# A change to a kernel

A Trainium2 kernel in raw Bass. Each change is traced through the code before it is run; then its result is given, and at the end why.

## The inputs

The reference program's inputs, by name, type and shape:

~~~text
L0_attn_x: float32 [2, 1024, 512]
L0_attn_Wq: float32 [512, 512]
L0_attn_bq: float32 [512]
L0_attn_Wk: float32 [128, 512]
L0_attn_bk: float32 [128]
L0_attn_Wv: float32 [128, 512]
L0_attn_bv: float32 [128]
L0_attn_Wo: float32 [512, 512]
L0_attn_bo: float32 [512]
L0_ffn_gate_w: float32 [1408, 512]
L0_ffn_up_w: float32 [1408, 512]
L0_ffn_down_w: float32 [512, 1408]
L0_ffn_gate_s: float32 [1408]
L0_ffn_up_s: float32 [1408]
L0_ffn_down_s: float32 [512]
~~~

## The kernel

This version passes the check below. Parts that the changes do not touch are left out, as marked.

~~~python
import itertools
from contextlib import ExitStack
import numpy as np
import concourse.bass as bass
import concourse.mybir as mybir
F32 = mybir.dt.float32
F32R = mybir.dt.float32r
BF16 = mybir.dt.bfloat16
ALU = mybir.AluOpType
ACT = mybir.ActivationFunctionType
AX = mybir.AxisListType
B, T, D = 2, 1024, 512
NKV, HD, F = 8, 16, 1408
KT = D // 128
FI = F // 128
NG = B * NKV
LEAD = 4
NP_ = 8
QPART = (0, 1, 0)
KPART = (0, 0, 1)
NC_ = 16 * len(KPART)
class Count:
    def __init__(self, sem):
        self.sem, self.v = sem, 0
    def add(self, n=1):
        self.v += n
        return (self, self.v)
    def now(self):
        return (self, self.v)
class Queue:
    def __init__(self):
        self.items, self.seen = [], {}
        self.exact, self.full = None, None
    def wait(self, *points):
        for c, v in points:
            if v > self.seen.get(c, 0):
                self.seen[c] = v
                self.items.append(lambda e, c=c, v=v: e.wait_ge(c.sem, v))
    def do(self, fn, c=None, n=1):
        if c is None:
            self.items.append(fn)
            return None
        self.items.append(lambda e: fn(e).then_inc(c.sem, n))
        return c.add(n)
    def run(self, e, flag):
        for f in self.items:
            f(e)
        low_bits = e.value_load(flag)
        with e.If(low_bits > 0):
            for f in self.full:
                f(e)
        with e.Else():
            for f in self.exact:
                f(e)
def post_ln_layer(nc, xT_d, x_d, wqk_d, wv_d, bqk_d, bv_d, wo_d, bo_d, wf_d, gs_d, us_d, ds_d,
                  cos_d, sin_d, id_d, sw_d, out_d):
    mscr = nc.dram_tensor("mscr", [2, 2, 4, 512], F32, kind="Internal").ap()
    pscr = nc.dram_tensor("pscr", [2 * 5, 2, 128, 1024], F32, kind="Internal").ap()
    vscr = nc.dram_tensor("vscr", [8, 256, 1024], F32, kind="Internal").ap()
    rscr = nc.dram_tensor("rscr", [8, 8, 1024], F32, kind="Internal").ap()
    with ExitStack() as ctx:
        def sb(name, shape, dt=F32):
            return ctx.enter_context(nc.sbuf_tensor(name, shape, dt))
        counts = []
        def count(name):
            counts.append(Count(ctx.enter_context(nc.semaphore(name))))
            return counts[-1]
        wo = sb("wo", [128, KT, 512])
        x1a = sb("x1a", [128, 8, 512])
        x1b = sb("x1b", [128, 8, 512])
        ds = sb("ds", [128, 512])
        bv = sb("bv", [128, 128])
        bqk = sb("bqk", [128, 5])
        gs = sb("gs", [128, FI])
        us = sb("us", [128, FI])
        ident = sb("ident", [128, 128])
        half = sb("half", [128, 8])
        st = sb("st", [128, 4, 6])
        mv = sb("mv", [128, 4, 2])
        ve = sb("ve", [128, 2, 4])
        nmx = sb("nmx", [128, 2, 16])
        msp = sb("msp", [128, 32], F32R)
        mrow = sb("mrow", [128, 2, 32])
        dn = sb("dn", [128, 64])
        rn = sb("rn", [128, 64])
        lowb = sb("lowb", [128, 1])
        ones = sb("ones", [128, 1])
        flag = sb("flag", [1, 1], mybir.dt.int32)
        base_a = nc.sbuf_base
        A = sb("A", [128, 17152])
        wqk = A[:, 0:2560].rearrange("p (m k c) -> p m k c", m=5, k=KT)
        wv = A[:, 2560:3072].rearrange("p (k c) -> p k c", k=KT)
        xT = A[:, 3072:7168].rearrange("p (h k t) -> p h k t", h=2, k=KT)
        cosT = A[:, 7168:8192]
        sinT = A[:, 8192:9216]
        qraw = [A[:, 9216 + 1024 * i:10240 + 1024 * i] for i in range(2)]
        qrots = [A[:, 11264 + 1024 * i:12288 + 1024 * i] for i in range(2)]
        bo = A[:, 13312:13824]
        swap = A[:, 13824:13952]
        wf = A[:, 0:16896].rearrange("p (i j c) -> p i j c", i=FI, j=3)
        NB_ = 9216 + 512 * NP_ + 2208 + 1024 + 6144 + 1024
        base = nc.sbuf_base
        Bn = sb("Bn", [128, NB_])
        def at(name, off, shape, dt=F32):
            return nc.alloc_sbuf_tensor_at(name, shape, dt, offset=base + off)
        o = 0
        Qt, Kt = [], []
        for i in range(3):
            Qt.append(at(f"Qt{i}", 4 * o, [128, 2, 1024], F32R))
            Kt.append(at(f"Kt{i}", 4 * o + 8192, [128, 1024], F32R))
            o += 3072
        Pb = [Bn[:, o + 512 * i:o + 512 * i + 512] for i in range(NP_)]
# ... lines 113 to 119 left out
        AT = [Bn[:, o + 1024 * i:o + 1024 * i + 1024] for i in range(6)]
        o += 6144
        RB = Bn[:, o:o + 1024]
        o += 1024
        assert o == NB_
        PSA = ctx.enter_context(nc.psum_tensor("PSA", [128, 4, 512], F32))
        PS2 = ctx.enter_context(nc.psum_tensor("PS2", [128, 3, 512], F32))
        PV = ctx.enter_context(nc.psum_tensor("PV", [128, 512], F32))
        sp, pe, act, dve, pool = (Queue() for _ in range(5))
        def load(dst, src, name, q=sp):
            c = count(name)
            return q.do(lambda e: e.dma_start(dst, src), c, 16)
        r_wqk = [None] * 5
        r_xT = [[None, None], [None, None]]
        r_xT[0][0] = load(xT[:, 0], xT_d[0, 0], "l_xT0")
        r_wqk[4] = load(wqk[:, 4], wqk_d[:, 4], "l_wk", act)
        r_xT[0][1] = load(xT[:, 1], xT_d[0, 1], "l_xT1")
        r_bqk = load(bqk[:, :], bqk_d, "l_bqk", act)
        r_wqk[0] = load(wqk[:, 0], wqk_d[:, 0], "l_wq0")
        r_swap = load(swap, sw_d, "l_swap", act)
        r_sin = load(sinT, sin_d, "l_sin")
        r_cos = load(cosT, cos_d, "l_cos")
        r_wv = load(wv, wv_d, "l_wv")
        r_bv = load(bv[:, :], bv_d, "l_bv")
        for m in (1, 2, 3):
            r_wqk[m] = load(wqk[:, m], wqk_d[:, m], f"l_wq{m}")
        r_id = load(ident[:, :], id_d, "l_id2")
        r_late = {}
        def load_late(*names):
            where = {"wo": (wo[:, :, :], wo_d), "bo": (bo, bo_d), "ds": (ds[:, :], ds_d), "gs": (gs[:, :], gs_d),
                     "us": (us[:, :], us_d)}
            for nm in names:
                r_late[nm] = load(*where[nm], f"l_{nm}")
        def load_x(b, part):
            t = slice(2 * part, 2 * part + 2)
            r_late[f"x{b}{part}"] = load(x1[b][:, t, :], x_d[b][:, t, :], f"l_x{b}{part}")
# ... lines 156 to 166 left out
        def add_bo(b):
            pool.wait(r_late["bo"])
            for t in range(8):
                pool.wait(r_late[f"x{b}{t // 2}"])
                v = pool.do(lambda e, t=t: e.tensor_tensor(x1[b][:, t, :], x1[b][:, t, :], bo, ALU.add), c_xb)
            r_xb.append(v)
        c_fill = count("c_fill")
        c_rel = [count("c_rel0"), count("c_rel1")]
        ring = [1]
        def slot():
            s = 1 - ring[0]
            ring[0] = s
            pe.wait(c_rel[s].now())
            return s, PSA[:, 2 * s:2 * s + 2, :]
        c_ev = count("c_ev")
        c_rot = [count(f"c_rot{i}") for i in range(2)]
        c_rp = count("c_rp")
        c_hm = count("c_hm")
# ... lines 185 to 187 left out
        qn = [0]
        free_raw = [(), ()]
        c_parts = [count(f"c_parts{i}") for i in range(2)]
        r_parts = {}
        last_xT = {}
        r_idle = []
        def product(ps, b, m, h, k, c):
            pe.wait(r_wqk[m], r_xT[b][h])
            last_xT[b] = pe.do(lambda e: e.matmul(ps, wqk[:, m, k, :], xT[:, h, k, :], start=(k == 0), stop=(k == KT - 1)),
                               c)
            return last_xT[b]
        def project(b, m, idle=False):
            s, ps = (None, PS2[:, 0:2, :]) if idle else slot()
            if idle:
                pe.wait(r_idle[-1])
            for h in range(2):
                for k in range(KT):
                    r = product(ps[:, h, :], b, m, h, k, c_fill if (h, k) == (1, KT - 1) else None)
                    if idle and (h, k) != (1, KT - 1):
                        yield
            i = qn[0] % 2
            qn[0] += 1
            raw, qrot = qraw[i], qrots[i]
            act.wait(r, r_bqk, *free_raw[i])
            r_ev = act.do(lambda e: e.activation(raw.rearrange("p (a t) -> p a t", a=2), ps, ACT.Identity,
                                                 bias=bqk[:, m:m + 1]), c_ev if idle else c_rel[s])
            if idle:
                r_idle.append(r_ev)
            sp.wait(r_ev)
            sp.do(lambda e: e.dma_start(qrot[0:64, :], raw[64:128, :]), c_rot[i], 16)
            r_rot = sp.do(lambda e: e.dma_start(qrot[64:128, :], raw[0:64, :]), c_rot[i], 16)
            pool.wait(r_ev, r_rot, r_cos, r_sin)
            pool.do(lambda e: e.tensor_tensor(raw, raw, cosT, ALU.mult), c_rpp)
            r = pool.do(lambda e: e.tensor_tensor(qrot, qrot, sinT, ALU.mult), c_rpp)
            pool.wait(r)
            r = pool.do(lambda e: e.tensor_tensor(raw, raw, qrot, ALU.add), c_rpp)
            yield
            act.wait(r)
            r = act.do(lambda e: e.copy(qrot.bitcast(F32R), raw), c_hm)
            pool.wait(r)
            r = pool.do(lambda e: e.tensor_tensor(raw, raw, qrot, ALU.subtract), c_rpp)
            yield
            sp.wait(r)
            write_parts(b, m, i)
        def write_parts(b, m, i):
            for a, part in enumerate((qrots[i], qraw[i])):
                r_parts[b, m] = sp.do(lambda e, a=a, part=part: e.dma_start(pscr[5 * b + m, a], part), c_parts[i], 16)
            free_raw[i] = (r_parts[b, m],)
        c_swp = count("c_swp")
        c_cs = count("c_cs")
        c_lo = count("c_lo")
        def turn_pairs(i, h, bank, r_ev):
            cols = slice(512 * h, 512 * h + 512)
            raw, qrot, cos, sin = (x[:, cols] for x in (qraw[i], qrots[i], cosT, sinT))
            pe.wait(r_ev, r_swap)
            r_sw = pe.do(lambda e: e.matmul(bank, swap, raw, start=True, stop=True), c_swp)
            pool.wait(r_ev, r_sw, r_cos)
            r_c = pool.do(lambda e: e.tensor_tensor(raw, raw, cos, ALU.mult), c_cs)
            dve.wait(r_sw, r_sin)
            r_free = dve.do(lambda e: e.tensor_tensor(qrot, bank, sin, ALU.mult), c_rp)
            dve.wait(r_free, r_c)
            r = dve.do(lambda e: e.tensor_tensor(raw, raw, qrot, ALU.add), c_rp)
            act.wait(r)
            r_hi = act.do(lambda e: e.copy(qrot.bitcast(F32R), raw), c_hm)
            dve.wait(r_hi)
            r_lo = dve.do(lambda e: e.tensor_tensor(raw, raw, qrot, ALU.subtract), c_lo)
            return r_hi, r_lo, r_free
        def values(b, idle=False):
            s, ps = (None, PS2[:, 0:2, :]) if idle else slot()
            if idle:
                pe.wait(r_idle[-1])
            pe.wait(r_wv)
            for t in range(8):
                pe.wait(r_xT[b][t // 4])
                for k in range(KT):
                    last = t == 7 and k == KT - 1
                    r = pe.do(lambda e, t=t, k=k: e.matmul(
                        ps[:, t // 4, 128 * (t % 4):128 * (t % 4) + 128],
                        xT[:, t // 4, k, 128 * (t % 4):128 * (t % 4) + 128], wv[:, k, :],
                        start=(k == 0), stop=(k == KT - 1)), c_fill if last else None)
                if idle and t < 7:
                    yield
            last_xT[b] = r
            dve.wait(r, r_bv, r_cst)
            for h in range(2):
                v = dve.do(lambda e, h=h: e.tensor_tensor(
                    Vp[:, b, 4 * h:4 * h + 4, :, 0:HD],
                    ps[:, h, :].rearrange("p (t v c) -> p t v c", t=4, v=NKV),
                    bv[:, :].rearrange("p (o v c) -> p o v c", o=1, v=NKV).to_broadcast([128, 4, NKV, HD]),
                    ALU.add), c_v if idle or h == 0 else c_rel[s])
            r_vp[b] = v
            if idle:
                r_idle.append(v)
            yield
        r_vp = {}
        c_mr = [count(f"c_mr{i}") for i in range(3)]
        r_s2last = {}
        r_rep = {}
        def gather(n):
            b, kv = divmod(n, NKV)
            i = n % 3
            if n >= 3:
                sp.wait(r_s2last[n - 3])
            sp.wait(r_parts[b, 4])
            h0 = 4 * (kv % 2)
            ks = pscr[5 * b + 4].rearrange("a (r h) t -> a r h t", h=8)[:, :, kv, :]
            qs = pscr[5 * b + kv // 2].rearrange("a (r h) t -> a r h t", h=8)
            for p in (0, 64):
                for j in range(3):
                    sp.do(lambda e, p=p, j=j: e.dma_start(
                        Kt[i][p + 16 * j:p + 16 * j + 16, :].bitcast(F32), ks[KPART[j]]), c_rep[i], 16)
            sp.wait(r_parts[b, kv // 2])
            for p in (0, 64):
                h = h0 + p // 32
                for j in range(3):
                    v = sp.do(lambda e, p=p, h=h, j=j: e.dma_start(
                        Qt[i][p + 16 * j:p + 16 * j + 16, :, :].bitcast(F32), qs[QPART[j], :, h:h + 2, :]),
                        c_rep[i], 16)
            r_rep[n, 0] = r_rep[n, 1] = v
        c_rep0 = [count(f"c_rep0{h}") for h in range(2)]
        def gather_k0(r_hi, r_lo):
            for q, part, j, r in ((sp, 0, 0, r_hi), (act, 0, 1, r_hi), (sp, 1, 2, r_lo)):
                q.wait(r)
                src = (qrots, qraw)[part][0][0:128:8, :]
                for p in (0, 64):
                    free = q.do(lambda e, p=p, j=j, src=src: e.dma_start(
                        Kt[0][p + 16 * j:p + 16 * j + 16, :].bitcast(F32), src), c_rep0[0], 16)
            return free
        def gather_q0(qh, r_hi, r_lo):
            cols = slice(512 * qh, 512 * qh + 512)
            for part, j, r in ((0, 0, r_hi), (0, 2, r_hi), (1, 1, r_lo)):
                for g in range(4):
                    q = act if qh == 0 and g >= 2 else sp
                    q.wait(r)
                    p = 64 * (g // 2) + 16 * j
                    v = q.do(lambda e, p=p, g=g, part=part: e.dma_start(
                        Qt[0][p:p + 16, g % 2, cols].bitcast(F32), (qrots, qraw)[part][1][g:128:8, cols]),
                        c_rep0[qh], 16)
            r_rep[0, qh] = v
        c_mx = count("c_mx")
        c_ms = count("c_ms")
        c_md = [count(f"c_md{i}") for i in range(2)]
        r_mr = {}
        def maxima(n, g, qt):
            i = n % 3
            s, ps = slot()
            pe.wait(r_rep[n, qt // 4])
            for h in range(2):
                p = 64 * (g // 2)
                r = pe.do(lambda e, h=h, p=p: e.matmul(
                    ps[:, h, :], Qt[i][p:p + NC_, g % 2, 128 * qt:128 * qt + 128],
                    Kt[i][p:p + NC_, 512 * h:512 * h + 512], start=True, stop=True),
                          c_fill if h == 1 else None)
                if h == 0:
                    yield
            dve.wait(r)
            hh = 2 * n + qt // 4
            if hh >= 2:
                dve.wait(r_msp[hh - 2])
            c0 = 4 * g + qt % 4
            r_mxs[hh, s] = dve.do(lambda e: e.tensor_reduce(nmx[:, hh % 2, c0:c0 + 1], ps, AX.XY, ALU.max,
                                                            negate=True), c_rel[s])
        r_mxs = {}
        r_msp = {}
        def turn_max(hh):
# ... lines 353 to 366 left out
            if hh >= 2:
                sp.wait(r_mr[hh - 2])
            out = mscr[hh % 2].rearrange("a g (t b c) -> b (a g t) c", t=4, b=4)
            r_mw[hh] = sp.do(lambda e: e.dma_start(out, mrow[:, hh % 2, :]), c_md[hh % 2], 16)
# ... lines 371 to 394 left out
        r_den = {}
        def scores(n, qh, kt, g):
            i = n % 3
            c = s2n[0]
            s2n[0] += 1
            pe.wait(r_exp[c - 3] if c >= 3 else r_idle[-1])
            pe.wait(r_mr[2 * n + qh], r_rep[n, qh])
            rows = slice(64 * (g // 2), 64 * (g // 2) + NC_ + 2)
            r = pe.do(lambda e: e.matmul(PS2[:, c % 3, :], Kt[i][rows, 128 * kt:128 * kt + 128],
                                         Qt[i][rows, g % 2, 512 * qh:512 * qh + 512], start=True, stop=True), c_s2)
            r_s2last[n] = r
            act.wait(r)
            if c >= NP_:
                act.wait(r_pv[(c - NP_) // 4])
            r_exp[c] = act.do(lambda e: e.activation(Pb[c % NP_], PS2[:, c % 3, :], ACT.Exp, scale=0.25), c_exp)
        def weigh(u):
            n, w = divmod(u, 16)
            qh, kt = divmod(w, 8)
            b, kv = divmod(n, NKV)
            if kt == 0:
                pe.wait(r_vp[b])
                if u >= 8:
                    pe.wait(r_pve[2 * n + qh - 1])
            for g in range(4):
                c = 4 * u + g
# ... lines 420 to 426 left out
            if kt == 7:
                finish(n, qh, r)
        def finish(n, qh, r):
            b, kv = divmod(n, NKV)
            h = 2 * n + qh
# ... lines 432 to 443 left out
        def regroup(kc):
            sp.wait(*r_num[4 * kc + 2], *r_num[4 * kc + 3])
            if kc >= 1:
                sp.wait(r_recip[kc - 1])
            src = vscr[kc].rearrange("(h r) t -> h r t", r=32)
            r = sp.do(lambda e: e.dma_start(dn[:, :], src[:, 16, :].rearrange("h (a c) -> h a c", c=64)), c_dr, 16)
            dve_later.append((kc, r))
            if kc >= 6:
                sp.wait(r_pj[0])
            r_nr[kc] = sp.do(lambda e: e.dma_start(AT[kc % 6], src[:, 0:16, :]), c_nr[kc % 2], 16)
# ... lines 454 to 480 left out
        r_x1 = {}
        def normalise(dst, src, r_src, done, then):
            n = len(src)
            dve.wait(*r_src, *last_ln)
# ... lines 485 to 518 left out
        def whole(*gens):
            for g in gens:
                for _ in g:
                    pass
        def spread(gen, n, w, gaps):
            blocks.setdefault((n, w), []).append(gen)
            u = 16 * n + w
            for gap in gaps:
                u += gap
                background.setdefault(divmod(u, 16), []).append(lambda: next(gen, None))
        blocks = {}
        cur = [0]
        background = {}
        def put(n, w, f):
            background.setdefault((n, w), []).append(f)
        pe.wait(r_v1)
        for _ in range(3):
            pe.do(lambda e: e.matmul(PV[:, :], Vflat[:, 0:128], Vflat[:, 0:512], start=True, stop=True))
        banks = [slot()[1], slot()[1]]
        def fill(i, h, ks=range(KT)):
            m = (4, 0)[i]
            for k in ks:
                r = product(banks[i][:, h, :], 0, m, h, k, c_fill if k == KT - 1 else None)
            if ks[-1] < KT - 1:
                return None
            act.wait(r, r_bqk)
            return act.do(lambda e: e.activation(qraw[i][:, 512 * h:512 * h + 512], banks[i][:, h, :], ACT.Identity,
                                                 bias=bqk[:, m:m + 1]), c_ev if h == 0 else c_rel[i])
        qn[0] = 2
        r_k = [fill(0, 0), fill(0, 1)]
        r_part = [turn_pairs(0, h, PS2[:, h, :], r_k[h]) for h in range(2)]
        r_q = [fill(1, 0)]
        fill(1, 1, range(1))
        gather_k0(*r_part[1][0:2])
        r_part.append(turn_pairs(1, 0, PS2[:, 2, :], r_q[0]))
        gather_q0(0, *r_part[2][0:2])
        r_q.append(fill(1, 1, range(1, KT)))
        r_part.append(turn_pairs(1, 1, PV[:, :], r_q[1]))
        r_idle.append(r_part[3][2])
        vals, second = values(0, True), project(0, 1, True)
        next(vals)
        gather_q0(1, *r_part[3][0:2])
        for i, m in enumerate((4, 0)):
            sp.wait(r_part[2 * i + 1][1])
            write_parts(0, m, i)
            free_raw[i] += (c_rep0[0].now(), c_rep0[1].now())
        gather(1)
        stream = [(n, qt, g) for n in range(NG) for qh in range(2) for qt in range(4 * qh, 4 * qh + 4)
                  for g in (2, 0, 3, 1)]
        def steps():
            for k, (n, qt, g) in enumerate(stream):
                yield from maxima(n, g, qt)
                if k % 16 == 15:
                    turn_max(k // 16)
                yield
        halves = steps()
        def advance(k):
            for _ in range(k):
                next(halves, None)
        fine = itertools.chain(vals, second)
        for k in range(8):
            advance(4)
            next(fine, None)
        for k in range(LEAD):
            advance(4)
            next(fine, None)
        for _ in range(16 - 1 - 8 - LEAD):
            next(fine, None)
        put(0, 2, lambda: next(second, None))
        put(0, 4, lambda: next(second, None))
        put(0, 0, lambda: load_late("wo", "bo", "ds", "gs", "us"))
        for part in range(4):
            put(part // 2, 8 * (part % 2), lambda part=part: load_x(0, part))
            put(2 + part // 2, 8 * (part % 2), lambda part=part: load_x(1, part))
        put(1, 10, lambda: add_bo(0))
        put(3, 10, lambda: add_bo(1))
        spread(project(0, 2), 0, 9, (6, 2))
        spread(project(0, 3), 1, 10, (6, 2))
        def load_b1():
            sp.wait(last_xT[0])
            for h in range(2):
                r_xT[1][h] = load(xT[:, h], xT_d[1, h], f"l_xTb{h}")
        put(4, 0, load_b1)
        spread(project(1, 4), 4, 8, (6, 2))
        spread(project(1, 0), 5, 4, (6, 2))
        spread(values(1), 6, 14, ())
        for m in (1, 2, 3):
            spread(project(1, m), 2 * m + 5 - m // 2, 2, (6, 2))
        r_w = {}
        def load_ffn(i):
            sp.wait(last_xT[1])
            if i >= 4:
                sp.wait(r_parts[1, 2], r_parts[1, 3], r_xb[1])
            r_w[i] = load(wf[:, i], wf_d[:, i], f"l_wf{i}")
# ... lines 613 to 617 left out
        def add_low(i):
            low = wf[:, i].rearrange("p j c -> p (j c)").bitcast(U16).rearrange("p (j c two) -> p j c two", j=3, two=2)
            pool.wait(r_w[i])
            if i == 0:
                pool.wait(r_pj[0])
            for j in range(3):
                pool.wait(*r_low[-1:])
                dst = lowsum if (i, j) == (0, 0) else lowf
                r_low.append(pool.do(lambda e, j=j, dst=dst: e.tensor_copy(dst, low[:, j, :, 0]), c_low))
                if dst is lowf:
                    pool.wait(r_low[-1])
                    r_low.append(pool.do(lambda e: e.tensor_tensor(lowsum, lowsum, lowf, ALU.add), c_low))
        def low_bits():
            dve.wait(r_low[-1])
            r = dve.do(lambda e: e.tensor_reduce(lowb[:, :], lowsum, AX.X, ALU.max), c_flag)
            r_low.append(r)
            yield
            s, ps = slot()
            pe.wait(r, r_cst)
            r = pe.do(lambda e: e.matmul(ps[0:1, 0, 0:1], lowb[:, :], ones[:, :], start=True, stop=True), c_fill)
            dve.wait(r)
            r = dve.do(lambda e: e.tensor_scalar(flag[:, :], ps[0:1, 0, 0:1], 0.0, None, ALU.is_gt), c_rel[s])
            for q in (sp, pe, act, dve, pool):
                q.wait(r)
            yield
        for t2 in range(4):
            spread(out_project(0, t2), 9, 3 + 2 * t2, (1,))
        for n in range(NG):
            if n + 2 < NG:
                put(n, {0: 10, 6: 5}.get(n, 3), lambda n=n: gather(n + 2))
        for i in range(FI):
            w = 11 * 16 + 14 + i if i < 4 else 12 * 16 + 13 + 2 * (i - 4)
            put(w // 16, w % 16, lambda i=i: load_ffn(i))
            w = 12 * 16 + 4 + 3 * i
            put(w // 16, w % 16, lambda i=i: add_low(i))
# ... lines 653 to 655 left out
        U = 16 * NG
        SPLIT = U - 13
        def unit(u, fill=None):
            if u < U:
                n, w = divmod(u, 16)
# ... lines 661 to 693 left out
        c_wr = [[count(f"c_wr{i}_{p}") for p in range(2)] for i in range(FI)]
        def bank(t):
            return PS2[:, t, :] if t < 3 else PV[:, :]
        sg = [at("sg0", 8192, [128, 512])[:, :], at("sg1", 28672, [128, 512])[:, :]]
# ... lines 698 to 705 left out
        hTf = [at(f"hTf{i}", 30720 + 2048 * i, [128, 512])[:, :] for i in range(3)]
        def copy_weights(i, part, *waits):
            sp.wait(r_w[i], *waits)
            for j in ((0, 1), (2,))[part]:
                r_wr[i, part] = sp.do(lambda e, j=j: e.dma_start(wr[i][j][:, :].bitcast(F32), wf[:, i, j]),
                                      c_wr[i][part], 16)
        r_wr = {}
        free_b = []
        def feed_forward(exact):
# ... lines 715 to 831 left out
            def down(tb, i):
                q = tb * FI + i
                if i == 0:
                    pe.wait(*([r_exp[4 * U - 1], r_pve[2 * NG - 1]] if tb == 0 else r_zf[tb - 1]))
                    if exact and tb == 0:
                        pe.wait(r_bank[2])
                for t in range(4):
                    r = down_tile(tb, i, t, c_dn if t == 3 else None)
                r_dn[q] = r
# ... lines 841 to 869 left out
                def scale(t):
                    dve.wait(got[t], *r_zd[t // 2])
                    r = dve.do(lambda e: e.tensor_tensor(zz[t], bank(t), ds[:, :], ALU.mult), c_z)
                    q, c = (dve, c_z) if t == 3 else (pool, c_za)
                    q.wait(r)
                    r_add[t] = q.do(lambda e: e.tensor_tensor(zz[t], zz[t], x1[1][:, 4 + t, :], ALU.add), c)
                def measure(t):
                    dve.wait(r_add[t])
                    r = dve.do(lambda e: e.bn_stats(st[:, t, :], zz[t]), c_st)
                    dve.wait(r)
                    r = dve.do(lambda e: e.bn_aggr(mv[:, t, :], st[:, t, :]), c_st)
                    pool.wait(r)
                    r = pool.do(lambda e: e.tensor_scalar(ve[:, 0, t:t + 1], mv[:, t, 1:2], 1e-5, None, ALU.add), c_ve)
                    pool.wait(r)
                    r_pow[t] = pool.do(lambda e: e.tensor_tensor(ve[:, 1, t:t + 1], ve[:, 0, t:t + 1],
                                                                 half[:, 0:1], ALU.pow), c_ve)
                def store(t):
                    dve.wait(r_pow[t])
                    r = dve.do(lambda e: e.tensor_scalar(zz[t], zz[t], mv[:, t, 0:1], ve[:, 1, t:t + 1],
                                                         ALU.subtract, ALU.mult), c_o)
                    sp.wait(r)
                    t0 = 512 * 3 + 128 * t
                    sp.do(lambda e: e.dma_start(out_d[t0:t0 + 128, :], zz[t]), c_out[t // 2], 16)
# ... lines 893 to 924 left out
            OP = 5 if exact else 3
# ... lines 926 to 955 left out
            last_norm()
            sp.wait(*(c.now() for c in (*c_out, *c_num, *c_md, *c_parts, c_rw)))
        queues = (sp, pe, act, dve, pool)
        for i, waits in enumerate(((r_s2last[NG - 2],), (r_s2last[NG - 2], r_pv[8 * 16 - 1]), (r_pj[0],), ())):
            copy_weights(i, 0, *waits, *((r_low[-1],) if i == 3 else ()))
            if 1 <= i < 3:
                copy_weights(i, 1, *((r_low[-1],) if i == 2 else ()))
        common = [q.items for q in queues]
        before = [c.v for c in counts], [dict(q.seen) for q in queues], ring[0], list(last_ln), s2n[0]
# ... lines 965 to 980 left out
        def _(e):
            sp.run(e, flag[0:1, 0:1])
        @block.tensor
        def _(e):
            pe.run(e, flag[0:1, 0:1])
        @block.scalar
        def _(e):
            act.run(e, flag[0:1, 0:1])
        @block.vector
        def _(e):
            dve.run(e, flag[0:1, 0:1])
        @block.gpsimd
        def _(e):
            pool.run(e, flag[0:1, 0:1])
def kernel(**inputs):
    import concourse.bacc as bacc
    from concourse.bass_utils import run_bass_kernel_spmd
    g = {k: np.asarray(v) for k, v in inputs.items()}
    x = g["L0_attn_x"]
    perm = np.array([16 * h + 8 * a + d for a in range(2) for d in range(8) for h in range(8)])
    wqk = np.concatenate([g["L0_attn_Wq"].reshape(4, 128, D)[:, perm], g["L0_attn_Wk"][perm][None]])
    bqk = np.concatenate([g["L0_attn_bq"].reshape(4, 128)[:, perm], g["L0_attn_bk"][perm][None]])
    rows = lambda v, n=128: np.ascontiguousarray(np.broadcast_to(v[None, :], (n, v.shape[0])))
    inv = (np.float32(1) / np.power(np.float32(10000), np.arange(0, 16, 2, dtype=np.float32) / np.float32(16)))
    ang = (inv.astype(np.float32)[:, None] * np.arange(T, dtype=np.float32)[None]).astype(np.float64)
    cos, sin = np.cos(ang).astype(np.float32), np.sin(ang).astype(np.float32)
    cosT = np.concatenate([np.repeat(cos, 8, 0)] * 2)
    sinT = np.concatenate([np.repeat(-sin, 8, 0), np.repeat(sin, 8, 0)])
    wgu = lambda w: w.reshape(FI, 128, KT, 128).transpose(3, 0, 2, 1).reshape(128, FI, 512)
    arrays = {
        "xT": x.transpose(0, 2, 1).reshape(B, KT, 128, 2, 512).transpose(0, 3, 2, 1, 4),
        "x": x.reshape(B, 8, 128, D).transpose(0, 2, 1, 3),
        "wqk": wqk.reshape(5, 128, KT, 128).transpose(3, 0, 2, 1),
        "wv": g["L0_attn_Wv"].reshape(128, KT, 128).transpose(2, 1, 0),
        "bqk": bqk.T,
        "bv": rows(g["L0_attn_bv"]),
        "wo": g["L0_attn_Wo"].T.reshape(KT, 128, D).transpose(1, 0, 2),
        "bo": rows(g["L0_attn_bo"]),
        "wf": np.stack([wgu(g["L0_ffn_gate_w"]), wgu(g["L0_ffn_up_w"]),
                        g["L0_ffn_down_w"].reshape(D, FI, 128).transpose(2, 1, 0)], 2),
        "gs": g["L0_ffn_gate_s"].reshape(FI, 128).T,
        "us": g["L0_ffn_up_s"].reshape(FI, 128).T,
        "ds": rows(g["L0_ffn_down_s"]),
        "cosT": cosT,
        "sinT": sinT,
        "ident": np.eye(128, dtype=np.float32),
        "swap": np.roll(np.eye(128, dtype=np.float32), 64, 0),
    }
    arrays = {f"in_{k}": np.ascontiguousarray(v) for k, v in arrays.items()}
    nc = bacc.Bacc("TRN2", target_bir_lowering=False, num_devices=1)
    args = [nc.dram_tensor(k, v.shape, mybir.dt.from_np(v.dtype), kind="ExternalInput").ap()
            for k, v in arrays.items()]
    out = nc.dram_tensor("out_dram", (B * T, D), F32, kind="ExternalOutput").ap()
    post_ln_layer(nc, *args, out)
    r = run_bass_kernel_spmd(nc, [arrays], core_ids=[0])
    return r.results[0]["out_dram"].reshape(B, T, D)
~~~

## The check

Each version is built for the chip and then run in the instruction-level simulator with its race detector on. The run must end, and the outputs must be finite and agree with the reference within bounds. A version can fail by a data race, a semaphore race, a deadlock, NaN or inf, wrong values, a read of memory that it has not written, or a refusal by the build. The simulator fills memory that was never written with NaN and refuses most reads of bytes that still belong to an earlier tile.

## Change 1, to the kernel above

~~~diff
--- before.py
+++ after.py
@@ -1,4 +1,3 @@
-import itertools
 from contextlib import ExitStack
 import numpy as np
 import concourse.bass as bass
@@ -53,7 +52,7 @@
             for f in self.exact:
                 f(e)
 def post_ln_layer(nc, xT_d, x_d, wqk_d, wv_d, bqk_d, bv_d, wo_d, bo_d, wf_d, gs_d, us_d, ds_d,
-                  cos_d, sin_d, id_d, sw_d, out_d):
+                  cos_d, sin_d, id_d, sw_d, sel_d, out_d):
     mscr = nc.dram_tensor("mscr", [2, 2, 4, 512], F32, kind="Internal").ap()
     pscr = nc.dram_tensor("pscr", [2 * 5, 2, 128, 1024], F32, kind="Internal").ap()
     vscr = nc.dram_tensor("vscr", [8, 256, 1024], F32, kind="Internal").ap()
@@ -85,7 +84,7 @@
         rn = sb("rn", [128, 64])
         lowb = sb("lowb", [128, 1])
         ones = sb("ones", [128, 1])
-        flag = sb("flag", [1, 1], mybir.dt.int32)
+        flag = sb("flag", [1, 8], mybir.dt.int32)
         base_a = nc.sbuf_base
         A = sb("A", [128, 17152])
         wqk = A[:, 0:2560].rearrange("p (m k c) -> p m k c", m=5, k=KT)
@@ -97,12 +96,17 @@
         qrots = [A[:, 11264 + 1024 * i:12288 + 1024 * i] for i in range(2)]
         bo = A[:, 13312:13824]
         swap = A[:, 13824:13952]
+        sel_in = A[:, 13952:14720]
+        rcos = [A[:, 15488 + 512 * i:16000 + 512 * i] for i in range(3)]
         wf = A[:, 0:16896].rearrange("p (i j c) -> p i j c", i=FI, j=3)
         NB_ = 9216 + 512 * NP_ + 2208 + 1024 + 6144 + 1024
         base = nc.sbuf_base
         Bn = sb("Bn", [128, NB_])
         def at(name, off, shape, dt=F32):
             return nc.alloc_sbuf_tensor_at(name, shape, dt, offset=base + off)
+        sel = at("sel", base_a - base + 4 * 14720, [128, 6, 128], F32R)
+        hi_r = [at(f"hi_r{i}", base_a - base + 4 * (11264 + 1024 * i), [128, 1024], F32R) for i in range(2)]
+        lo_r = [at(f"lo_r{i}", base_a - base + 4 * (9216 + 1024 * i), [128, 1024], F32R) for i in range(2)]
         o = 0
         Qt, Kt = [], []
         for i in range(3):
@@ -137,6 +141,7 @@
         r_bqk = load(bqk[:, :], bqk_d, "l_bqk", act)
         r_wqk[0] = load(wqk[:, 0], wqk_d[:, 0], "l_wq0")
         r_swap = load(swap, sw_d, "l_swap", act)
+        r_sel = load(sel_in.rearrange("p (m c) -> p m c", m=6), sel_d, "l_sel", act)
         r_sin = load(sinT, sin_d, "l_sin")
         r_cos = load(cosT, cos_d, "l_cos")
         r_wv = load(wv, wv_d, "l_wv")
@@ -196,23 +201,30 @@
             last_xT[b] = pe.do(lambda e: e.matmul(ps, wqk[:, m, k, :], xT[:, h, k, :], start=(k == 0), stop=(k == KT - 1)),
                                c)
             return last_xT[b]
-        def project(b, m, idle=False):
-            s, ps = (None, PS2[:, 0:2, :]) if idle else slot()
-            if idle:
-                pe.wait(r_idle[-1])
+        def project(b, m, banks=None, after=()):
+            if banks is None:
+                s, ps = slot()
+                banks = [ps[:, h, :] for h in range(2)]
+            else:
+                s = None
+                pe.wait(*after)
             for h in range(2):
                 for k in range(KT):
-                    r = product(ps[:, h, :], b, m, h, k, c_fill if (h, k) == (1, KT - 1) else None)
-                    if idle and (h, k) != (1, KT - 1):
+                    r = product(banks[h], b, m, h, k, c_fill if (h, k) == (1, KT - 1) else None)
+                    if s is None and (h, k) != (1, KT - 1):
                         yield
             i = qn[0] % 2
             qn[0] += 1
             raw, qrot = qraw[i], qrots[i]
             act.wait(r, r_bqk, *free_raw[i])
-            r_ev = act.do(lambda e: e.activation(raw.rearrange("p (a t) -> p a t", a=2), ps, ACT.Identity,
-                                                 bias=bqk[:, m:m + 1]), c_ev if idle else c_rel[s])
-            if idle:
+            if s is None:
+                for h in range(2):
+                    r_ev = act.do(lambda e, h=h: e.activation(raw[:, 512 * h:512 * h + 512], banks[h], ACT.Identity,
+                                                              bias=bqk[:, m:m + 1]), c_ev)
                 r_idle.append(r_ev)
+            else:
+                r_ev = act.do(lambda e: e.activation(raw.rearrange("p (a t) -> p a t", a=2), ps, ACT.Identity,
+                                                     bias=bqk[:, m:m + 1]), c_rel[s])
             sp.wait(r_ev)
             sp.do(lambda e: e.dma_start(qrot[0:64, :], raw[64:128, :]), c_rot[i], 16)
             r_rot = sp.do(lambda e: e.dma_start(qrot[64:128, :], raw[0:64, :]), c_rot[i], 16)
@@ -228,34 +240,53 @@
             r = pool.do(lambda e: e.tensor_tensor(raw, raw, qrot, ALU.subtract), c_rpp)
             yield
             sp.wait(r)
-            write_parts(b, m, i)
-        def write_parts(b, m, i):
-            for a, part in enumerate((qrots[i], qraw[i])):
+            write_parts(b, m, i, qrots[i], qraw[i])
+        def write_parts(b, m, i, *parts):
+            for a, part in enumerate(parts):
                 r_parts[b, m] = sp.do(lambda e, a=a, part=part: e.dma_start(pscr[5 * b + m, a], part), c_parts[i], 16)
             free_raw[i] = (r_parts[b, m],)
         c_swp = count("c_swp")
         c_cs = count("c_cs")
         c_lo = count("c_lo")
-        def turn_pairs(i, h, bank, r_ev):
-            cols = slice(512 * h, 512 * h + 512)
-            raw, qrot, cos, sin = (x[:, cols] for x in (qraw[i], qrots[i], cosT, sinT))
+        def cols_of(i, h):
+            return [x[:, 512 * h:512 * h + 512] for x in (qraw[i], qrots[i], cosT, sinT)]
+        def swap_pairs(i, h, bank, r_ev):
+            raw = cols_of(i, h)[0]
             pe.wait(r_ev, r_swap)
-            r_sw = pe.do(lambda e: e.matmul(bank, swap, raw, start=True, stop=True), c_swp)
-            pool.wait(r_ev, r_sw, r_cos)
-            r_c = pool.do(lambda e: e.tensor_tensor(raw, raw, cos, ALU.mult), c_cs)
+            return pe.do(lambda e: e.matmul(bank, swap, raw, start=True, stop=True), c_swp)
+        def cosines(i, h, dst, r_ev):
+            raw, _, cos, _ = cols_of(i, h)
+            pool.wait(r_ev, r_cos)
+            return pool.do(lambda e: e.tensor_tensor(dst, raw, cos, ALU.mult), c_cs)
+        def sines(i, h, bank, rc, r_sw, r_c):
+            raw, qrot, _, sin = cols_of(i, h)
             dve.wait(r_sw, r_sin)
             r_free = dve.do(lambda e: e.tensor_tensor(qrot, bank, sin, ALU.mult), c_rp)
             dve.wait(r_free, r_c)
-            r = dve.do(lambda e: e.tensor_tensor(raw, raw, qrot, ALU.add), c_rp)
+            return r_free, dve.do(lambda e: e.tensor_tensor(raw, rc, qrot, ALU.add), c_rp)
+        def split(i, h, r, q, c):
+            raw = cols_of(i, h)[0]
             act.wait(r)
-            r_hi = act.do(lambda e: e.copy(qrot.bitcast(F32R), raw), c_hm)
-            dve.wait(r_hi)
-            r_lo = dve.do(lambda e: e.tensor_tensor(raw, raw, qrot, ALU.subtract), c_lo)
-            return r_hi, r_lo, r_free
-        def values(b, idle=False):
+            hi, lo = (x[i][:, 512 * h:512 * h + 512] for x in (hi_r, lo_r))
+            r = act.do(lambda e: e.copy(hi, raw), c_hm)
+            q.wait(r)
+            return q.do(lambda e: e.tensor_tensor(lo, raw, hi.bitcast(F32), ALU.subtract), c)
+        c_sel = count("c_sel")
+        c_pick = [count(f"c_pick{i}") for i in range(2)]
+        def pick(i, h, m0, bank, r):
+            pe.wait(r, r_selr)
+            for j, x in enumerate((hi_r, lo_r)):
+                v = pe.do(lambda e, j=j, x=x: e.matmul(bank, sel[:, m0 + j, :], x[i][:, 512 * h:512 * h + 512],
+                                                       start=(j == 0), stop=(j == 1)), c_sel if j else None)
+            return v
+        def place(q, dst, src, r):
+            q.wait(r)
+            if q is act:
+                return q.do(lambda e: e.copy(dst, src), c_pick[0])
+            return q.do(lambda e: e.tensor_copy(dst, src), c_pick[1])
+        def values(b, idle=False, after=()):
             s, ps = (None, PS2[:, 0:2, :]) if idle else slot()
-            if idle:
-                pe.wait(r_idle[-1])
+            pe.wait(*after)
             pe.wait(r_wv)
             for t in range(8):
                 pe.wait(r_xT[b][t // 4])
@@ -276,8 +307,6 @@
                     bv[:, :].rearrange("p (o v c) -> p o v c", o=1, v=NKV).to_broadcast([128, 4, NKV, HD]),
                     ALU.add), c_v if idle or h == 0 else c_rel[s])
             r_vp[b] = v
-            if idle:
-                r_idle.append(v)
             yield
         r_vp = {}
         c_mr = [count(f"c_mr{i}") for i in range(3)]
@@ -303,27 +332,7 @@
                     v = sp.do(lambda e, p=p, h=h, j=j: e.dma_start(
                         Qt[i][p + 16 * j:p + 16 * j + 16, :, :].bitcast(F32), qs[QPART[j], :, h:h + 2, :]),
                         c_rep[i], 16)
-            r_rep[n, 0] = r_rep[n, 1] = v
-        c_rep0 = [count(f"c_rep0{h}") for h in range(2)]
-        def gather_k0(r_hi, r_lo):
-            for q, part, j, r in ((sp, 0, 0, r_hi), (act, 0, 1, r_hi), (sp, 1, 2, r_lo)):
-                q.wait(r)
-                src = (qrots, qraw)[part][0][0:128:8, :]
-                for p in (0, 64):
-                    free = q.do(lambda e, p=p, j=j, src=src: e.dma_start(
-                        Kt[0][p + 16 * j:p + 16 * j + 16, :].bitcast(F32), src), c_rep0[0], 16)
-            return free
-        def gather_q0(qh, r_hi, r_lo):
-            cols = slice(512 * qh, 512 * qh + 512)
-            for part, j, r in ((0, 0, r_hi), (0, 2, r_hi), (1, 1, r_lo)):
-                for g in range(4):
-                    q = act if qh == 0 and g >= 2 else sp
-                    q.wait(r)
-                    p = 64 * (g // 2) + 16 * j
-                    v = q.do(lambda e, p=p, g=g, part=part: e.dma_start(
-                        Qt[0][p:p + 16, g % 2, cols].bitcast(F32), (qrots, qraw)[part][1][g:128:8, cols]),
-                        c_rep0[qh], 16)
-            r_rep[0, qh] = v
+            r_rep[n, 0] = r_rep[n, 1] = (v,)
         c_mx = count("c_mx")
         c_ms = count("c_ms")
         c_md = [count(f"c_md{i}") for i in range(2)]
@@ -331,7 +340,7 @@
         def maxima(n, g, qt):
             i = n % 3
             s, ps = slot()
-            pe.wait(r_rep[n, qt // 4])
+            pe.wait(*r_rep[n, qt // 4])
             for h in range(2):
                 p = 64 * (g // 2)
                 r = pe.do(lambda e, h=h, p=p: e.matmul(
@@ -398,7 +407,7 @@
             c = s2n[0]
             s2n[0] += 1
             pe.wait(r_exp[c - 3] if c >= 3 else r_idle[-1])
-            pe.wait(r_mr[2 * n + qh], r_rep[n, qh])
+            pe.wait(r_mr[2 * n + qh], *r_rep[n, qh])
             rows = slice(64 * (g // 2), 64 * (g // 2) + NC_ + 2)
             r = pe.do(lambda e: e.matmul(PS2[:, c % 3, :], Kt[i][rows, 128 * kt:128 * kt + 128],
                                          Qt[i][rows, g % 2, 512 * qh:512 * qh + 512], start=True, stop=True), c_s2)
@@ -534,35 +543,85 @@
         pe.wait(r_v1)
         for _ in range(3):
             pe.do(lambda e: e.matmul(PV[:, :], Vflat[:, 0:128], Vflat[:, 0:512], start=True, stop=True))
+        act.wait(r_sel)
+        r_selr = act.do(lambda e: e.copy(sel[:, :, :], sel_in.rearrange("p (m c) -> p m c", m=6)), c_pick[0])
         banks = [slot()[1], slot()[1]]
-        def fill(i, h, ks=range(KT)):
+        def fill(i, h, *ks):
             m = (4, 0)[i]
             for k in ks:
                 r = product(banks[i][:, h, :], 0, m, h, k, c_fill if k == KT - 1 else None)
-            if ks[-1] < KT - 1:
-                return None
+            return r
+        def evacuate(i, h, r):
             act.wait(r, r_bqk)
-            return act.do(lambda e: e.activation(qraw[i][:, 512 * h:512 * h + 512], banks[i][:, h, :], ACT.Identity,
-                                                 bias=bqk[:, m:m + 1]), c_ev if h == 0 else c_rel[i])
+            raw = cols_of(i, h)[0]
+            return act.do(lambda e: e.activation(raw, banks[i][:, h, :], ACT.Identity,
+                                                 bias=bqk[:, (4, 0)[i]:(4, 0)[i] + 1]), c_ev)
+        def place_k(h, r):
+            v = []
+            for p, q in ((0, act), (64, dve)):
+                v.append(place(q, Kt[0][p:p + NC_, 512 * h:512 * h + 512], banks[0][p:p + NC_, h, :], r))
+            return v
+        r = fill(0, 0, 0, 1, 2, 3)
+        e_k0 = evacuate(0, 0, r)
+        x_k0 = cosines(0, 0, rcos[0], e_k0)
+        fill(0, 1, 0, 1)
+        w_k0 = swap_pairs(0, 0, PS2[:, 0, :], e_k0)
+        r = fill(0, 1, 2, 3)
+        e_k1 = evacuate(0, 1, r)
+        x_k1 = cosines(0, 1, rcos[1], e_k1)
+        _, r = sines(0, 0, PS2[:, 0, :], rcos[0], w_k0, x_k0)
+        d_k0 = split(0, 0, r, dve, c_lo)
+        fill(1, 0, 0)
+        w_k1 = swap_pairs(0, 1, PS2[:, 1, :], e_k1)
+        f_k1, r = sines(0, 1, PS2[:, 1, :], rcos[1], w_k1, x_k1)
+        fill(1, 0, 1)
+        p_k0 = pick(0, 0, 0, banks[0][:, 0, :], d_k0)
+        place_k(0, p_k0)
+        d_k1 = split(0, 1, r, dve, c_lo)
+        r = fill(1, 0, 2, 3)
+        e_q0 = evacuate(1, 0, r)
+        x_q0 = cosines(1, 0, rcos[2], e_q0)
+        fill(1, 1, 0)
+        p_k1 = pick(0, 1, 0, banks[0][:, 1, :], d_k1)
+        v_k = place_k(1, p_k1)
+        w_q0 = swap_pairs(1, 0, PS2[:, 2, :], e_q0)
+        _, r = sines(1, 0, PS2[:, 2, :], rcos[2], w_q0, x_q0)
+        d_q0 = split(1, 0, r, dve, c_lo)
+        r = fill(1, 1, 1, 2, 3)
+        v_q0 = []
+        for a, q in ((0, act), (1, dve)):
+            p_q = pick(1, 0, 2 + 2 * a, PS2[:, a, :], d_q0)
+            v_q0.append(place(q, Qt[0][:, a, 0:512], PS2[:, a, :], p_q))
+        r_rep[0, 0] = (*v_k, *v_q0)
+        e_q1 = evacuate(1, 1, r)
+        pe.wait(*v_k, e_q1)
         qn[0] = 2
-        r_k = [fill(0, 0), fill(0, 1)]
-        r_part = [turn_pairs(0, h, PS2[:, h, :], r_k[h]) for h in range(2)]
-        r_q = [fill(1, 0)]
-        fill(1, 1, range(1))
-        gather_k0(*r_part[1][0:2])
-        r_part.append(turn_pairs(1, 0, PS2[:, 2, :], r_q[0]))
-        gather_q0(0, *r_part[2][0:2])
-        r_q.append(fill(1, 1, range(1, KT)))
-        r_part.append(turn_pairs(1, 1, PV[:, :], r_q[1]))
-        r_idle.append(r_part[3][2])
-        vals, second = values(0, True), project(0, 1, True)
-        next(vals)
-        gather_q0(1, *r_part[3][0:2])
-        for i, m in enumerate((4, 0)):
-            sp.wait(r_part[2 * i + 1][1])
-            write_parts(0, m, i)
-            free_raw[i] += (c_rep0[0].now(), c_rep0[1].now())
-        gather(1)
+        def second_half():
+            raw, qrot, cos, sin = cols_of(1, 1)
+            w = swap_pairs(1, 1, PV[:, :], e_q1)
+            act.wait(w)
+            r = act.do(lambda e: e.copy(qrot, PV[:, :]), c_ev)
+            pool.wait(w, r)
+            pool.do(lambda e: e.tensor_tensor(raw, raw, cos, ALU.mult), c_cs)
+            r = pool.do(lambda e: e.tensor_tensor(qrot, qrot, sin, ALU.mult), c_cs)
+            pool.wait(r)
+            r = pool.do(lambda e: e.tensor_tensor(raw, raw, qrot, ALU.add), c_cs)
+            yield
+            d = split(1, 1, r, pool, c_cs)
+            yield
+            v = []
+            for a, bank in ((0, PS2[:, 2, :]), (1, PV[:, :])):
+                p = pick(1, 1, 2 + 2 * a, bank, d)
+                v.append(place(act, Qt[0][:, a, 512:1024], bank, p))
+            r_rep[0, 1] = v
+            sp.wait(d_k1)
+            write_parts(0, 4, 0, *(x[0][:, :].bitcast(F32) for x in (hi_r, lo_r)))
+            sp.wait(d_q0, d)
+            write_parts(0, 0, 1, *(x[1][:, :].bitcast(F32) for x in (hi_r, lo_r)))
+            free_raw[0] += (p_k1,)
+            free_raw[1] += (p,)
+            gather(1)
+            yield
         stream = [(n, qt, g) for n in range(NG) for qh in range(2) for qt in range(4 * qh, 4 * qh + 4)
                   for g in (2, 0, 3, 1)]
         def steps():
@@ -575,24 +634,41 @@
         def advance(k):
             for _ in range(k):
                 next(halves, None)
-        fine = itertools.chain(vals, second)
-        for k in range(8):
+        half1 = second_half()
+        vals = values(0, True, v_q0)
+        advance(4)
+        next(half1)
+        next(vals)
+        for k in range(7):
             advance(4)
-            next(fine, None)
+            if k == 2:
+                next(half1)
+            if k == 4:
+                next(half1)
+                fine = project(0, 1, (PS2[:, 2, :], PV[:, :]), r_rep[0, 1])
+            if k < 4:
+                next(vals)
+                next(vals, None)
+            else:
+                next(fine)
+                next(fine)
+        second = fine
+        third = project(0, 2, (PS2[:, 0, :], PS2[:, 1, :]), (r_vp[0],))
+        fine = [second, second, *[third] * 8]
         for k in range(LEAD):
             advance(4)
-            next(fine, None)
-        for _ in range(16 - 1 - 8 - LEAD):
-            next(fine, None)
-        put(0, 2, lambda: next(second, None))
-        put(0, 4, lambda: next(second, None))
+            for _ in range(3 if k < 2 else 2):
+                next(fine.pop(0))
+        put(0, 3, lambda: next(second))
+        put(0, 5, lambda: next(second, None))
+        put(0, 7, lambda: next(third))
+        put(0, 9, lambda: next(third, None))
         put(0, 0, lambda: load_late("wo", "bo", "ds", "gs", "us"))
         for part in range(4):
             put(part // 2, 8 * (part % 2), lambda part=part: load_x(0, part))
             put(2 + part // 2, 8 * (part % 2), lambda part=part: load_x(1, part))
         put(1, 10, lambda: add_bo(0))
         put(3, 10, lambda: add_bo(1))
-        spread(project(0, 2), 0, 9, (6, 2))
         spread(project(0, 3), 1, 10, (6, 2))
         def load_b1():
             sp.wait(last_xT[0])
@@ -636,7 +712,7 @@
             pe.wait(r, r_cst)
             r = pe.do(lambda e: e.matmul(ps[0:1, 0, 0:1], lowb[:, :], ones[:, :], start=True, stop=True), c_fill)
             dve.wait(r)
-            r = dve.do(lambda e: e.tensor_scalar(flag[:, :], ps[0:1, 0, 0:1], 0.0, None, ALU.is_gt), c_rel[s])
+            r = dve.do(lambda e: e.tensor_scalar(flag[0:1, 0:1], ps[0:1, 0, 0:1], 0.0, None, ALU.is_gt), c_rel[s])
             for q in (sp, pe, act, dve, pool):
                 q.wait(r)
             yield
@@ -992,6 +1068,16 @@
         @block.gpsimd
         def _(e):
             pool.run(e, flag[0:1, 0:1])
+def select_rows():
+    sel = np.zeros((128, 6, 128), np.float32)
+    for s in range(2):
+        for j in range(3):
+            for r in range(16):
+                row = 64 * s + 16 * j + r
+                sel[8 * r, KPART[j], row] = 1
+                for a in range(2):
+                    sel[8 * r + 2 * s + a, 2 + 2 * a + QPART[j], row] = 1
+    return sel
 def kernel(**inputs):
     import concourse.bacc as bacc
     from concourse.bass_utils import run_bass_kernel_spmd
@@ -1025,6 +1111,7 @@
         "sinT": sinT,
         "ident": np.eye(128, dtype=np.float32),
         "swap": np.roll(np.eye(128, dtype=np.float32), 64, 0),
+        "sel": select_rows(),
     }
     arrays = {f"in_{k}": np.ascontiguousarray(v) for k, v in arrays.items()}
     nc = bacc.Bacc("TRN2", target_bir_lowering=False, num_devices=1)
~~~

### Trace

1. The hunks, in order.
   - The `itertools` import goes, `sel_d` becomes an argument, and `flag` becomes [1, 8].
   - A gains `sel_in` (13952:14720) and `rcos` (15488:17024). The aliases are `sel` (from 14720), `hi_r` (over `qrots`) and `lo_r` (over `qraw`).
   - There is a new load, `l_sel`. `project` takes banks and `after`.
   - `write_parts` takes its sources as arguments.
   - `turn_pairs` becomes `swap_pairs`, `cosines`, `sines` and `split`. `pick` and `place` are added, with `c_sel` and `c_pick`.
   - `values` takes `after` and no longer appends to `r_idle`. `gather_k0`, `gather_q0` and `c_rep0` go. `r_rep` entries become tuples.
   - The prologue is rewritten, and project(0,1) and project(0,2) run in idle banks. The `flag` write is narrowed, and `select_rows` is added.

2. Layout. `sel_in` is 768 = 6*128 columns and ends at 14720. `sel` ends at 15488. The three `rcos` pieces end at 17024, under 17152. `at` adds `base`, so an offset of `base_a - base + 4*14720` resolves to `base_a + 58880`. Does A start at `base_a`? With no padding it does. With 32-byte start padding, the old 4-byte `flag` would leave `base_a` short of A, but [1, 8] is 32 bytes and ends on the boundary. The aliases then match at 4*11264 and 4*9216.

3. Do `wf` loads overwrite `sel` or `rcos` too early? Pieces 9 and 10 cover 13824:16896. `load_ffn` has `sp.wait(last_xT[1])`, a PE point later than every pick. PE had waited on `r_selr` and `d_q0`, so the ACT read of `sel_in` and the DVE reads of `rcos` are also done.

4. The selection matrix. `perm` puts head h, element r at row 8r+h. For K, `sel[8r, KPART[j], 64s+16j+r]` takes hi for j=0,1 and lo for j=2. For Q, row 8r+2s+a goes through index 2+2a+QPART[j], so g=2s+a lands at base 64s, slice a. `pick(..., 2+2a)` uses 2+2a with hi and 3+2a with lo. These are the same sources as the deleted DMAs. `sel`, `hi_r` and `lo_r` are all F32R, written by ACT, DVE or Pool in that dtype, so each matmul's operands match. The output is fp32 in one bank.

5. K chain, half 0. `e_k0` empties bank 0. Pool writes rcos[0] after `r_ev, r_cos`. PE swaps into PS2[0]. DVE waits for `r_sw` and then `r_c` before writing `raw`, so both readers of raw are finished. ACT writes hi after that add. DVE writes lo in place after `q.wait(r)`, when ACT has read raw. `p_k0` reuses PSA bank 0 after `d_k0`, which follows `e_k0`. `fill(1,0,0)` leaves a group open in PSA bank 2 while swap and pick use other banks, so no start flag clears it. The same holds for bank 3.

6. `place_k`: ACT reads partitions 0:48 and DVE reads 64:112 of one bank at once. Is this a collision? The Trainium skill's PSUM page counts conflicts per bank and 32-partition quadrant. These are quadrants 0,1 against 2,3, so they are disjoint. The next PE write there comes after `pe.wait(*v_k, e_q1)`.

7. `Qt[0][:, a, 0:512]` is written over all 128 rows, including 48 and 49, which `scores` reads through NC_+2. Could that erase the maxima? Those depend on maxima matmuls, which wait for every member of `r_rep[0,0]`. The zeros land first. The second half is the same through `r_rep[0,1]`. Kt is placed only in 48-row slices, so its extra rows stay. The exact write of those rows in `turn_max` is left out.

8. Do the slots still wait? Prologue evacuations no longer increment `c_rel`, so the first maxima waits on `c_rel[0]` value 0, which is no wait. The guard is `pe.wait(*v_k, e_q1)`: `v_k` covers the reads of banks 0 and 1 (ACT and DVE finish their copies in FIFO order), and `e_q1` follows `e_q0` on ACT, so banks 2 and 3 are empty. Later slots count DVE releases from 0, as `now()` does.

9. Q half 0. `w_q0` uses PS2[2]. The picks overwrite PS2[0] and PS2[1] after `d_q0`, later on DVE than both K reads. `values` then starts in PS2[0:2] after `v_q0`, both copies.

10. `second_half`. PV is swapped into and copied by ACT to qrot, and Pool multiplies. Pool has no `r_sin` wait. Is sin loaded? DVE waited for it in `sines`, PE waited for `d_k0`, and `w` follows on PE; Pool waits for `w`, so the chain holds. The wait on `c_cs` before the add covers both products. Picks go to PS2[2] (its DVE reader precedes `d_q0`) and PV (its ACT reader precedes `d`).

11. DRAM parts. `sp.wait(d_k1)` covers hi through DVE's own wait. `sp.wait(d_q0, d)` covers both Q halves. `free_raw` gets the part DMAs plus the last PE reads, set at k=4, before `second` reaches its evacuation.

12. Generator counts.
   - `advance(4)` is two items. There are 1+7+4 calls, so 24 items. Item 16 first needs `r_rep[0,1]` after eight calls; it is set after the sixth.
   - `vals` yields 8 times: one `next`, then eight more over k=0..3, and the ninth call has a default.
   - `second` gets 6 nexts in k=4..6 and 2 from the list, reaching yield 8 (after evacuation and the Pool add). `third` gets 8.
   - The list holds 10 and the loops pop 3+3+2+2 = 10. The calls at (0,3) and (0,7) reach yield 9, and those at (0,5) and (0,9) finish.
   - gather(2) at (0,10) needs `r_parts[0,1]`, recorded at (0,5). gather(4) at (2,3) needs `r_parts[0,2]`, recorded at (0,9).

13. Handover to attention. `third` waits for `r_vp[0]` before PS2[0:2]. `second` uses PS2[2] and PV after `r_rep[0,1]`. `scores` with c<3 waits for `r_idle[-1]`, the evacuation of `third`, later on ACT than that of `second`. The first `weigh` use of PV has no printed wait of its own, but earlier scores on PE carry this one. Both have separate buffers, i=0 and i=1.

14. Semaphores. `c_pick[0]` and `c_ev` belong to ACT, `c_pick[1]` and `c_lo` to DVE, `c_cs` to Pool, and `c_sel` to PE: one in-order writer each. Every wait names a point already traced, so no cycle of queues can form. Two semaphores are added net; the full total is not visible.

15. Left-out lines in `turn_max`, `weigh` and `unit` could use `r_rep` in its old form; nothing printed shows that. The two printed readers both unpack it.

16. No fault follows from the printed lines. The riskiest new access is the first reuse of the PSA banks by maxima, with no `c_rel` count behind it; `pe.wait(*v_k, e_q1)` closes it. The concurrent ACT and DVE reads of one bank come next, closed by disjoint quadrants. The forecast is a pass.

Verdict before the run: it passes the check (chance of passing: 82 in 100).

### Result

The version passed the check.

## Why change 1 passed

A near version read memory that it had not written, or went out of bounds:

~~~text
RuntimeError: Attempt to read data for sbuf tensor A (id: 27) accessed memory that's potentially conflicting with
  - hi_r0_50 (line 106, 
~~~

From that version to this one:

~~~diff
--- before.py
+++ after.py
@@ -241,7 +241,7 @@
             yield
             sp.wait(r)
-            write_parts(b, m, i)
-        def write_parts(b, m, i):
-            for a, part in enumerate((qrots[i], qraw[i])):
+            write_parts(b, m, i, qrots[i], qraw[i])
+        def write_parts(b, m, i, *parts):
+            for a, part in enumerate(parts):
                 r_parts[b, m] = sp.do(lambda e, a=a, part=part: e.dma_start(pscr[5 * b + m, a], part), c_parts[i], 16)
             free_raw[i] = (r_parts[b, m],)
@@ -266,10 +266,10 @@
             return r_free, dve.do(lambda e: e.tensor_tensor(raw, rc, qrot, ALU.add), c_rp)
         def split(i, h, r, q, c):
-            raw, qrot, _, _ = cols_of(i, h)
+            raw = cols_of(i, h)[0]
             act.wait(r)
             hi, lo = (x[i][:, 512 * h:512 * h + 512] for x in (hi_r, lo_r))
             r = act.do(lambda e: e.copy(hi, raw), c_hm)
             q.wait(r)
-            return q.do(lambda e: e.tensor_tensor(lo, raw, qrot, ALU.subtract), c)
+            return q.do(lambda e: e.tensor_tensor(lo, raw, hi.bitcast(F32), ALU.subtract), c)
         c_sel = count("c_sel")
         c_pick = [count(f"c_pick{i}") for i in range(2)]
@@ -616,7 +616,7 @@
             r_rep[0, 1] = v
             sp.wait(d_k1)
-            write_parts(0, 4, 0)
+            write_parts(0, 4, 0, *(x[0][:, :].bitcast(F32) for x in (hi_r, lo_r)))
             sp.wait(d_q0, d)
-            write_parts(0, 0, 1)
+            write_parts(0, 0, 1, *(x[1][:, :].bitcast(F32) for x in (hi_r, lo_r)))
             free_raw[0] += (p_k1,)
             free_raw[1] += (p,)
~~~

The weakest place is the new aliasing. `hi_r` and `lo_r` are tensors laid by `at` over `qrots` and `qraw`, which are views of `A`. `split` writes `hi` under the name `hi_r`. In the near version its Pool or DVE subtract then read `qrot`, a view of `A`, and `write_parts` read `qrots[i], qraw[i]`. The message says a read of `A` met `hi_r0`. It does not name the instruction; the first is likely the subtract of `split(0, 0, ...)`.

This version reads `hi.bitcast(F32)` in the subtract and passes `x[0][:, :].bitcast(F32)` and `x[1][:, :].bitcast(F32)` to `write_parts`. `lo` is written over `raw` only by the instruction that last reads it as `A`, and half 1 of `raw` uses other columns. Later `project` calls write `raw` and `qrot` as `A` before reading them as `A`.

The deciding rule is the check's: in most reads, bytes must be read under the tensor that holds them. It comes from the message and the check's statement, not from a skill page. The address and the waits are the same in both versions, so on a chip the near version would likely read the same bytes; not run.

The order of accesses holds as well: `pe.wait(*v_k, e_q1)` stands in for the missing `c_rel` counts.

The trace in hindsight. The pass was reached without the test the near version failed. Step 8 decided it: `pe.wait(*v_k, e_q1)` guards the four PSA banks. Steps 4, 5 and 11 check dtype, order and waits, but none asks under which name `hi` is read back, so step 16 ranks the wrong access as riskiest.

One false phrase, step 8: "Later slots count DVE releases". `project` through `slot()` also increments `c_rel[s]` from ACT, as in project(0, 3). Two smaller slips: step 1 says `r_rep` entries become tuples, but `r_rep[0, 1] = v` is a list, and step 15 counts two printed readers, but `project(0, 1, ..., r_rep[0, 1])` is a third, which unpacks it as `*after`.

The counts in step 12 hold on recount: 12 calls give 24 items, and the list of 10 is popped 3+3+2+2. The net of two semaphores holds too. Step 2 guessed at padding; the pass settles that the layout builds and reads correctly in the simulator. Steps 7, 13 and 15 leaned on left-out lines.

To carry over. When a change lays a new tensor over bytes of an older one, for instance to give them another dtype, list every later read of those bytes and check that it uses the name under which they were last written.
